# A change to a kernel

A Trainium2 kernel in raw Bass. Each change is traced through the code before it is run; then its result is given, and at the end why.

## The inputs

From the reference program:

~~~python
kernel_name = 'mk_metaformer_d1_conv_nhwc768_r4_41262d'
~~~

The reference program's inputs, by name, type and shape:

~~~text
x: float32 [4, 32, 32, 192]
L0_conv_Wq: float32 [192, 192]
L0_conv_bq: float32 [192]
L0_conv_Wk: float32 [192, 192]
L0_conv_bk: float32 [192]
L0_conv_Wv: float32 [192, 192]
L0_conv_bv: float32 [192]
L0_conv_Wp: float32 [192, 192]
L0_conv_bp: float32 [192]
L0_conv_rel_h: float32 [63, 16]
L0_conv_rel_w: float32 [63, 16]
L0_ffn_w1: float32 [768, 192]
L0_ffn_b1: float32 [768]
L0_ffn_alpha_w1: float32 [768]
L0_ffn_alpha_a1: float32 [192]
L0_ffn_w2: float32 [192, 768]
L0_ffn_b2: float32 [192]
L0_ffn_alpha_w2: float32 [192]
L0_ffn_alpha_a2: float32 [768]
~~~

## The kernel

This version passes the check below. Parts that the changes do not touch are left out, as marked.

~~~python
from contextlib import ExitStack
import concourse.bass as bass
from concourse import mybir
F32 = mybir.dt.float32
F16 = mybir.dt.float16
BF16 = mybir.dt.bfloat16
ALU = mybir.AluOpType
ACT = mybir.ActivationFunctionType
AX_X = mybir.AxisListType.X
P = 128
BATCH, GRID, C = 4, 32, 192
SEQ = GRID * GRID
TOKENS = BATCH * SEQ
NH = 12
HD = C // NH
QUAD = 4
NQUAD = NH // QUAD
# ... lines 18 to 20 left out
HALF = C // 2
GROUP = 512
TILES = GROUP // P
GROUPS = TOKENS // GROUP
HID = 768
# ... lines 26 to 31 stand in the diff
def need(eng, sem, value):
    if not isinstance(value, int) or value > 0:
        eng.wait_ge(sem, value)
class Group:
    def __init__(self, it, s):
        self.it, self.s, self.n = it, s, it * 2 + s
        self.first = isinstance(it, int) and self.n == 0
        self.last = isinstance(it, int) and self.n == GROUPS - 1
    def after(self, k):
        return Group(self.it + (self.s + k) // 2, (self.s + k) % 2)
# ... lines 42 to 50 left out
class Phase:
    def __init__(self, nc, name):
        self.nc, self.name, self.stack = nc, name, ExitStack()
# ... lines 54 to 58 left out
    def sb(self, name, shape, dt):
        return self.stack.enter_context(self.nc.sbuf_tensor(f"{self.name}_{name}", shape, dt))
    def ps(self, name, shape, dt):
        return self.stack.enter_context(self.nc.psum_tensor(f"{self.name}_{name}", shape, dt))
    def sem(self, name):
        return self.stack.enter_context(self.nc.semaphore(f"{self.name}_{name}"))
# ... lines 65 to 72 left out
class Keep:
    def __init__(self, nc, stack, name):
        self.nc, self.stack, self.name = nc, stack, name
    sb, sem = Phase.sb, Phase.sem
class Operands(Keep):
# ... lines 78 to 84 left out
    def __init__(self, nc, stack, kept, qk_dram, v_dram, bias_dram):
        super().__init__(nc, stack, "op")
        self.qk_dram, self.v_dram, self.bias_dram = qk_dram, v_dram, bias_dram
        self.mix_q = [kept] + [self.sb(f"mix_q{i}", [P, self.VARIANTS, QUAD, SEQ], F16) for i in (1, 2)]
        self.mix_k = [self.sb(f"mix_k{i}", [P, QUAD, SEQ], F16) for i in range(3)]
        self.v_u = [self.sb(f"v_u{i}", [P, KT, QUAD, SLOT], F32) for i in range(3)]
        self.ident = self.sb("ident", [P, P], F32)
        self.sum_pick = self.sb("sum_pick", [P, QUAD], F32)
        self.consts, self.const_step, self.hot_out = self.sem("consts"), self.sem("const_step"), self.sem("hot_out")
        self.loaded = [self.sem(f"loaded{i}") for i in range(3)]
        early, late = (m[:, :, :, :].rearrange("p v j t -> p (v j t)") for m in self.mix_q[1:])
        tokens = BATCH * SEQ
        self.q_parts = [early[:, i * tokens:(i + 1) * tokens].rearrange("p (b t) -> p b t", b=BATCH) for i in range(NQUAD)]
        self.row_table = early[:, NQUAD * tokens:NQUAD * tokens + 2 * GRID * P]
# ... lines 99 to 104 stand in the diff
        make_identity(pool, self.ident, const_step, consts)
        pool.memset(sum_pick[:, :], 0.0).then_inc(const_step, 1)
        pool.memset(hot_a[:, :], 0.0).then_inc(const_step, 1)
# ... lines 108 to 120 left out
        for tile, at, n, pattern in marks:
# ... lines 122 to 125 left out
        for i in range(3):
            for part in range(2):
                for at, hot, n in ((self.A_AT + part * BLK, hot_a, BLK), (self.B_AT + part * (BLK - 1), hot_b, BLK - 1)):
                    pool.dma_start(self.mix_k[i][at:at + n, :, :], hot[0:n, :].unsqueeze(1).to_broadcast([n, QUAD, SEQ])).then_inc(self.hot_out, 16)
            pool.dma_start(self.mix_k[i][self.MAX_ROW:P, :, :], ones[:, :].unsqueeze(1).to_broadcast([2, QUAD, SEQ])).then_inc(self.hot_out, 16)
        pool.wait_ge(self.hot_out, 16 * 15)
        pool.nop().then_inc(consts, 1)
    def load_qkv(self, sp, image, i):
        def q_or_k(which, part):
            chunk, half = ((which, i), (2, which))[i == 2]
            src = self.qk_dram[bass.ds(image, 1), chunk, part, half * QC:(half + 1) * QC, :]
            return src.rearrange("b (d j) t -> (b d) (j t)", d=HD)
        for r, part in enumerate((0, 0, 1, 1)):
            src = q_or_k(0, part).unsqueeze(1).to_broadcast([HD, self.VARIANTS, QUAD * SEQ])
            sp.dma_start(self.mix_q[i][r * HD:(r + 1) * HD, :, :, :].rearrange("p v j t -> p v (j t)"), src).then_inc(self.loaded[i], 16)
        for r, part in enumerate((0, 1, 0, 1)):
            sp.dma_start(self.mix_k[i][r * HD:(r + 1) * HD, :, :].rearrange("p j t -> p (j t)"), q_or_k(1, part)).then_inc(self.loaded[i], 16)
        sp.dma_start(self.v_u[i][:, :, :, :].rearrange("p k h e -> p k (h e)"),
                     self.v_dram[bass.ds(image, 1), :, :, i * QUAD * SLOT:(i + 1) * QUAD * SLOT].rearrange("b p k e -> (b p) k e")).then_inc(self.loaded[i], 16)
    def load_bias(self, sp, u, i):
# ... lines 146 to 148 left out
        for part in range(2):
            for at, n, fill in ((self.A_AT + part * BLK, BLK, a_parts), (self.B_AT + part * (BLK - 1), BLK - 1, b_parts)):
                for variant, t, first in fill:
                    src = self.bias_dram[bass.ds(u, 1), part, t, first * QUAD:(first + n) * QUAD, :]
                    src = src.rearrange("u (r j) q -> (u r) (j q)", j=QUAD)
                    if fill is a_parts and variant == 3:
                        sp.dma_start(self.mix_q[i][at:at + n, 3:5, :, :].rearrange("p v j t -> p v (j t)"),
                                     src.unsqueeze(1).to_broadcast([n, 2, QUAD * SEQ])).then_inc(self.loaded[i], 16)
                        continue
                    sp.dma_start(self.mix_q[i][at:at + n, variant, :, :].rearrange("p j t -> p (j t)"), src).then_inc(self.loaded[i], 16)
class FfnInputs(Keep):
    N_PARAMS = 3 + NH
    def __init__(self, nc, stack, area, x, wp, bp, b1, b2, att_dram):
        super().__init__(nc, stack, "fi")
        self.wp, self.bp, self.b1, self.b2, self.att_dram = wp, bp, b1, b2, att_dram
        self.x_v = x.rearrange("(n t p) c -> n p t c", t=TILES, p=P)
        self.wp_sb = self.sb("wp_sb", [P, NQUAD, C], F32)
        area, x_len, att_len = area[:, :, :, :].bitcast(F32).rearrange("p v j t -> p (v j t)"), TILES * C, NQUAD * GROUP
        self.x_in = [area[:, s * x_len:(s + 1) * x_len].rearrange("p (t c) -> p t c", c=C) for s in range(2)]
        self.att = [area[:, 2 * x_len + s * att_len:2 * x_len + (s + 1) * att_len].rearrange("p (g t) -> p g t", t=GROUP) for s in range(2)]
        rest = area[:, 2 * (x_len + att_len):]
        self.bp_row, self.b2_row, self.b1_sb = rest[:, 0:C], rest[:, C:2 * C], rest[:, 2 * C:2 * C + HT]
        self.params_in, self.wp_zeroed = self.sem("params_in"), self.sem("wp_zeroed")
        self.x_loaded = [self.sem(f"x_loaded{s}") for s in range(2)]
        self.att_loaded = [self.sem(f"att_loaded{s}") for s in range(2)]
    def clear(self, pool):
        pool.memset(self.wp_sb[:, :, :], 0.0).then_inc(self.wp_zeroed, 1)
    def load_biases(self, sp):
        for dst, src in ((self.bp_row, self.bp.partition_broadcast(P)), (self.b2_row, self.b2.partition_broadcast(P)), (self.b1_sb, self.b1)):
            sp.dma_start(dst[:, :], src).then_inc(self.params_in, 16)
    def load_wp(self, sp):
        sp.wait_ge(self.wp_zeroed, 1)
        for quad in range(NQUAD):
            for head in range(QUAD):
                r = (quad * QUAD + head) * HD
                sp.dma_start(self.wp_sb[head * SLOT:head * SLOT + HD, quad, :], self.wp[r:r + HD, :]).then_inc(self.params_in, 16)
# ... lines 185 to 193 stand in the diff
        self.own2 = self.sb("own2", [P, P // QUAD, QUAD], F32)
        self.own = self.sb("own", [P, QUAD], F32)
        self.mask_step, self.rel_in, self.own_made = (self.sem(n) for n in ("mask_step", "rel_in", "own_made"))
    def make_mask(self, pool):
        own2, mask_step = self.own2, self.mask_step
        pool.memset(own2[:, :, :], 0.0).then_inc(mask_step, 1)
        pool.wait_ge(mask_step, 1)
        pool.affine_select(out=own2[:, :, :], in_=own2[:, :, :], compare_op=ALU.not_equal, fill=1.0, base=0,
                           pattern=[[-QUAD, P // QUAD], [-1, QUAD]], channel_multiplier=1).then_inc(mask_step, 1)
    def load(self, sp):
        for t, src in enumerate((self.rel_h, self.rel_w)):
            for part in range(2):
                sp.dma_start(self.rel_rows[t][part * QC:(part + 1) * QC, :], src.unsqueeze(1).to_broadcast([HD, QUAD, REL])).then_inc(self.rel_in, 16)
    def make(self, dve):
        own, own2 = self.own, self.own2
        dve.wait_ge(self.mask_step, 2)
        dve.tensor_reduce(own[:, :], own2[:, :, :].rearrange("p a j -> p j a"), AX_X, ALU.add).then_inc(self.own_made, 1)
        dve.wait_ge(self.rel_in, 16 * 4)
# ... lines 212 to 219 stand in the diff
        w_v = ph.sb("w_v", [HALF, 2, C], F32)
        b_qk = ph.sb("b_qk", [P, 3], F32)
        s_qk = ph.sb("s_qk", [P, 3], F32)
# ... lines 223 to 237 stand in the diff
        qk_ps = [ph.ps(f"qk_ps{c}", [P, GROUP], F32) for c in range(3)]
        v_ps = ph.ps("v_ps", [P, TILES, 256], F32)
        weights_in = ph.sem("weights_in")
        zeroed, ident_made, consts_made, pool_consts = (ph.sem(n) for n in ("zeroed", "ident_made", "consts_made", "pool_consts"))
        x_loaded = [ph.sem(f"x_loaded{s}") for s in range(2)]
        stored = [ph.sem(f"stored{s}") for s in range(2)]
        stats_done, aggr_done, eps_done, pow_done = (ph.sem(n) for n in ("stats_done", "aggr_done", "eps_done", "pow_done"))
        newton, xn_done, xt_ready, t_done = (ph.sem(n) for n in ("newton", "xn_done", "xt_ready", "t_done"))
        qk_done, v_done, f32_done, hi_done, lo_done, v_out = (
            ph.sem(n) for n in ("qk_done", "v_done", "f32_done", "hi_done", "lo_done", "v_out"))
# ... lines 248 to 251 left out
        def _(sp):
            def load(g):
                sp.dma_start(x_in[g.s][:, :, :], x_v[bass.ds(g.n, 1), :, :, :].rearrange("n p t c -> (n p) t c")).then_inc(x_loaded[g.s], 16)
# ... lines 255 to 258 left out
            for w, b, at in ((wq, bq, 0), (wk, bk, QC)):
                sp.dma_start(w_qk[:, :, 2, at:at + QC], w[:, P:C].rearrange("(h p) c -> p h c", h=2)).then_inc(weights_in, 16)
                sp.dma_start(b_qk[at:at + QC, 2:3], b[P:C].rearrange("(p o) -> p o", o=1)).then_inc(weights_in, 16)
            for b, q0 in ((bq, 0), (bk, 1)):
                sp.dma_start(b_qk[:, q0:q0 + 1], b[0:P].rearrange("(p o) -> p o", o=1)).then_inc(weights_in, 16)
# ... lines 264 to 269 stand in the diff
                    load(g.after(2))
                image = g.it
                for c in range(3):
# ... lines 273 to 276 left out
                    for half, quad in (((0, 0), (1, 1)), (), ((0, 2),))[c]:
                        for part in range(2):
                            sp.dma_start(ops.q_parts[quad][part * QC:(part + 1) * QC, bass.ds(image, 1), g.s * GROUP:(g.s + 1) * GROUP],
                                         parts[g.s][half * QC:(half + 1) * QC, c, part:part + 1, :]).then_inc(stored[g.s], 16)
# ... lines 281 to 287 left out
        def _(pool):
# ... lines 289 to 298 left out
            tables.make_mask(pool)
            def emit(g):
                if not g.last:
                    inverse_std(g.after(1))
                for c in range(3):
# ... lines 304 to 309 stand in the diff
            def normalise(g):
                x_g, st, mv, rs = x_in[g.s], stats[g.s], meanvar[g.s], rstd[g.s]
# ... lines 312 to 322 left out
                dve.tensor_tensor(r1, r0, r0, ALU.mult).then_inc(newton, 1)
                dve.wait_ge(newton, g.n * 3 + 1)
                dve.scalar_tensor_tensor(out=r2, in0=r1, scalar=-0.5, in1=var_eps[g.s][:, :], op0=ALU.mult, op1=ALU.mult).then_inc(newton, 1)
                dve.wait_ge(newton, g.n * 3 + 2)
                dve.scalar_tensor_tensor(out=r1, in0=r2, scalar=1.5, in1=r0, op0=ALU.add, op1=ALU.mult).then_inc(newton, 1)
# ... lines 328 to 334 left out
            dve.memset(s_qk[:, 1:2], HD ** -0.5).then_inc(consts_made, 1)
            dve.memset(s_qk[QC:P, 2:3], HD ** -0.5).then_inc(consts_made, 1)
# ... lines 337 to 342 stand in the diff
                if not g.last:
                    normalise(g.after(1))
                need(dve, lo_done, (g.n - 1) * 3)
                for c in range(3):
                    dve.wait_ge(qk_done, g.n * 3 + c + 1)
                    dve.tensor_scalar(full[g.s][:, c, :], qk_ps[c][:, :], b_qk[:, c:c + 1], s_qk[:, c:c + 1], ALU.add, ALU.mult).then_inc(f32_done, 1)
                dve.wait_ge(v_done, g.n + 1)
                need(dve, stored[g.s], g.it * (16 * per_group))
                for t in range(TILES):
# ... lines 352 to 359 stand in the diff
                act.wait_ge(t_done, g.n + 1)
                need(act, v_done, g.n - 1)
                act.activation(x_t[g.s][:, :, :], t_ps[0:HALF, :, :], ACT.Copy).then_inc(xt_ready, 1)
            take_turned(FIRST)
            def emit(g):
                need(act, stored[g.s], g.it * (16 * per_group))
                for c in range(3):
                    act.wait_ge(f32_done, g.n * 3 + c + 1)
# ... lines 368 to 373 stand in the diff
            def turn(g):
                pe.wait_ge(xn_done, g.n + 1)
                need(pe, xt_ready, g.n)
# ... lines 377 to 380 left out
            pe.wait_ge(ident_made, 1)
            turn(FIRST)
            pe.wait_ge(weights_in, 16 * n_weights)
            def emit(g):
# ... lines 385 to 392 left out
                need(pe, v_out, g.n)
                for t in range(TILES):
                    for h in range(2):
                        last = pe.matmul(v_ps[:, t, 0:C], x_t[g.s][:, h, t * P:(t + 1) * P], w_v[:, h, :], start=(h == 0), stop=(h == 1))
# ... lines 397 to 447 stand in the diff
                    ops.load_bias(sp, 0, 0)
            sp.wait_ge(stored[0], 32 * NQUAD)
        @block.tensor
        def _(pe):
            for i, (quad, t) in enumerate(work):
# ... lines 453 to 466 stand in the diff
            prep.turn(pe, 1)
        def spots(i, t, ch):
            half, first = divmod(ch * PER, BLK)
            for other in range(2):
                places = []
                for part in range(2):
                    st = stage[i % 2][:, part, :, :].rearrange("p b (R C r c) -> p b R C r c", R=2, C=2, r=BLK)
                    if t == 0:
                        places.append(st[:, :, half, other, first:first + PER, :].rearrange("p b r c -> p r b c"))
                    else:
                        places.append(st[:, :, other, half, :, first:first + PER].rearrange("p b r c -> p c b r"))
                yield b_ps[(i * chunks + ch) % RING][:, :, :, other * BLK:(other + 1) * BLK], places[0], places[1]
# ... lines 479 to 488 stand in the diff
                    act.wait_ge(mm_done, k + 1)
                    for value, hi, lo in spots(i, t, ch):
                        last = act.activation(hi, value, ACT.Copy)
                    last.then_inc(hi_done, 1)
# ... lines 493 to 503 stand in the diff
                    for value, hi, lo in spots(i, t, ch):
                        last = dve.tensor_tensor(lo, value, hi, ALU.subtract)
                    last.then_inc(lo_done, 1)
                if i == 0:
                    prep.scales(dve)
# ... lines 509 to 511 left out
def phase_attention(nc, ops, ffn_in, max_dram, out_dram):
    STEPS = 2 * KT
    LAG = 2
    PRING = 4
    PIECES = QUAD * KT * 2
    PER_STEP = PIECES // STEPS
    LEAD = 3
    RING = 3
    with Phase(nc, "at") as ph:
        mix_q, mix_k, v_u, ident, sum_pick = ops.mix_q, ops.mix_k, ops.v_u, ops.ident, ops.sum_pick
# ... lines 522 to 537 left out
        scores_done, exp_done, pv_done = (ph.sem(n) for n in ("scores_done", "exp_done", "pv_done"))
        piece_done, reduced = ph.sem("piece_done"), ph.sem("reduced")
        max_done, max_turned, neg_hi, neg_done = (ph.sem(n) for n in ("max_done", "max_turned", "neg_hi", "neg_done"))
        o_out, sums_done, inv_done, wide_done, spread_done, norm_done = (
            ph.sem(n) for n in ("o_out", "sums_done", "inv_done", "wide_done", "spread_done", "norm_done"))
        o_stored = [ph.sem(f"o_stored{i}") for i in range(2)]
        block = ph.block()
        class Unit:
            def __init__(self, u, image, static):
                self.u, self.image, self.buf = u, image, static % 3
                self.quad = static % NQUAD
                self.turn = image
                self.first, self.last = isinstance(u, int) and u == 0, isinstance(u, int) and u == UNITS - 1
            def after(self, k):
                static = self.buf + k
                return Unit(self.u + k, self.image + static // 3, static)
# ... lines 554 to 561 left out
        def pieces(n):
            at = PIECES // 2 + (LEAD + n) * PER_STEP
            return list(range(at, at + PER_STEP))
        TURN_AT = {1: STEPS // 2 - LEAD, 0: STEPS - LEAD}
# ... lines 566 to 572 stand in the diff
            def take(*use):
                bank_of[use] = free.pop(0)
# ... lines 575 to 588 stand in the diff
                    if n == SUMS_AT[k]:
                        take("half", 1 - k)
                    if n == SPREAD_AT[k]:
                        free.append(bank_of["half", 1 - k])
# ... lines 593 to 610 left out
        def _(sp):
            def load(unit):
                ops.load_qkv(sp, unit.image, unit.buf)
                ops.load_bias(sp, unit.u, unit.buf)
            def load_max(unit, half):
                sp.wait_ge(neg_done, unit.u * 2 + half + 1)
                sp.dma_start(max_dram[half].rearrange("h r p -> r h p"), neg_max[half][:, :, :]).then_inc(neg_out[half], 16)
                sp.wait_ge(neg_out[half], (unit.u + 1) * 16)
                for variant in range(ops.VARIANTS):
                    sp.dma_start(mix_q[unit.buf][MAX_ROW:P, variant, :, half * GROUP:(half + 1) * GROUP],
                                 max_dram[half].rearrange("h (j t) p -> h j (t p)", j=QUAD)
                                 ).then_inc((max_spread if variant else max_loaded)[half], 16)
            def store(unit, half):
                sp.wait_ge(norm_done, unit.u * 2 + half + 1)
                dst = out_dram[bass.ds(unit.image * 2 + half, 1), :, unit.quad, :].rearrange("n p t -> (n p) t")
                sp.dma_start(dst, o_n[half][:, :]).then_inc(o_stored[half], 16)
            ops.load_qkv(sp, 0, 1)
            sp.wait_ge(ops.last_stored, 32 * NQUAD)
            ops.load_bias(sp, 1, 1)
# ... lines 630 to 641 stand in the diff
            each_unit(sp, emit)
            sp.wait_ge(o_stored[0], 16 * UNITS)
            sp.wait_ge(o_stored[1], 16 * (UNITS - 1))
            ffn_in.load_biases(sp)
            ffn_in.load(sp, FIRST)
# ... lines 647 to 651 left out
        def _(pe):
# ... lines 653 to 668 left out
            def scores(unit, n, j):
                half, kt = n // KT, TILE_ORDER[n % KT]
                pair = j // 2
                step = unit.u * STEPS + n
# ... lines 673 to 679 left out
            def weigh(unit, n):
                half, at = divmod(n, KT)
                kt = TILE_ORDER[at]
                step = unit.u * STEPS + n
                pe.wait_ge(exp_done, step * 2 + 2)
# ... lines 685 to 704 left out
            pe.wait_ge(consts, 3)
            pe.wait_ge(loaded[0], 16 * N_LOADS)
# ... lines 707 to 713 stand in the diff
                for n in range(STEPS):
                    if n % KT == 0:
                        pe.wait_ge(max_loaded[n // KT], (unit.u + 1) * 16)
                    if n % KT == 2:
                        pe.wait_ge(max_spread[n // KT], (unit.u + 1) * (16 * (ops.VARIANTS - 1)))
                    todo = [at for at in pieces(n) if at < PIECES or not unit.last]
                    if PIECES in todo:
                        pe.wait_ge(loaded[nxt.buf], (nxt.turn + 1) * (16 * N_LOADS))
                    for j in range(QUAD):
                        for at in todo[BEFORE[j]:BEFORE[j + 1]]:
# ... lines 724 to 730 stand in the diff
                    if n >= LAG:
                        weigh(unit, n - LAG)
                    elif not unit.first:
                        weigh(unit.after(-1), STEPS + n - LAG)
                    for at in todo[AFTER:]:
# ... lines 736 to 748 left out
        def _(act):
            def exps(unit, n):
                step = unit.u * STEPS + n
                need(act, pv_done, step - PRING + 1)
                for pair in range(2):
                    act.wait_ge(scores_done, step * 2 + pair + 1)
# ... lines 755 to 769 left out
        def _(dve):
# ... lines 771 to 774 left out
            def join_max(unit, half):
                owner = unit if half == 1 else unit.after(1)
                dve.wait_ge(reduced, owner.u * PIECES + (half + 1) * (PIECES // 2))
# ... lines 778 to 780 left out
            def negate(unit, half):
# ... lines 782 to 785 left out
                turned = r_bank("maxima", half)[0:QUAD * TILES, 0:P]
                dve.tensor_scalar(neg_max[half][:, 0, :], turned, -1.0, None, ALU.mult).then_inc(neg_hi, 1)
                dve.wait_ge(neg_hi, count)
                dve.scalar_tensor_tensor(out=neg_max[half][:, 1, :], in0=turned, scalar=-1.0, in1=neg_max[half][:, 0, :],
                                         op0=ALU.mult, op1=ALU.subtract).then_inc(neg_done, 1)
            def invert(unit, half):
# ... lines 792 to 795 left out
                dve.tensor_copy(inv_wide[half][:, :, :], inv[:, :].unsqueeze(2).to_broadcast([P, TILES * QUAD, SLOT])).then_inc(wide_done, 1)
            def normalise(unit, half):
                dve.wait_ge(spread_done, unit.u * 2 + half + 1)
                dve.tensor_tensor(o_n[half][:, :], o_sb[half][:, :], r_bank("half", half)[:, :], ALU.mult).then_inc(norm_done, 1)
            def step_pieces(unit, n):
                turned = [half for half, step in TURN_AT.items() if n == step and (half == 1 or not unit.last)]
                for half in turned:
                    join_max(unit, half)
# ... lines 804 to 810 stand in the diff
                if at == PIECES + PIECES // 2:
# ... lines 812 to 818 stand in the diff
                    step_pieces(unit, n)
                    for half, owner in ((1, None if unit.first else unit.after(-1)), (0, unit)):
# ... lines 821 to 823 left out
                            normalise(owner, half)
            each_unit(dve, emit)
# ... lines 826 to 857 stand in the diff
    def load(self, sp):
        w1, aw1, aa1, w2, aw2, aw2_cols, aa2 = self.dram
        for dst, src in ((self.w1_f[:, :, :], w1.rearrange("(t p) c -> p t c", p=P)), (self.w2_f[:, :, :], w2.rearrange("(h p) c -> p h c", h=2)),
                         (self.aw1_sb[:, :], aw1), (self.aw2_sb[:, :], aw2_cols), (self.s2_row[:, :], aw2.partition_broadcast(P)),
                         (self.aa1_row[:, :], aa1.partition_broadcast(P)), (self.aa2_row[:, :], aa2.partition_broadcast(P))):
            sp.dma_start(dst, src).then_inc(self.params_in, 16)
    def chain(self, dve, ins):
        ins.then_inc(self.chained, 1)
        self.links += 1
        dve.wait_ge(self.chained, self.links)
    def scales(self, dve):
        step, link = self.step, lambda ins: self.chain(dve, ins)
        dve.wait_ge(self.params_in, 16 * 7)
        dve.reciprocal(self.inv_w1[:, :], self.aw1_sb[:, :]).then_inc(self.scaled, 1)
        dve.reciprocal(self.inv_w2[:, :], self.aw2_sb[:, :]).then_inc(self.scaled, 1)
# ... lines 873 to 879 left out
        for at, edge, limit, op in ((0, 10.0, QP, ALU.min), (1, -10.0, QN, ALU.max)):
            link(dve.tensor_scalar(self.bound[:, at:at + 1], self.inv_a2, edge, MAGIC, ALU.mult, ALU.add))
            link(dve.tensor_scalar(self.bound[:, 2 + at:3 + at], self.bound[:, at:at + 1], MAGIC + limit, None, op))
    def quantise(self, pool):
        pool.wait_ge(self.scaled, 2)
        w1 = [(self.w1_f[:, i, :], self.w1_q[:, i, :], self.inv_w1[:, i:i + 1]) for i in range(HT)]
        w2 = [(self.w2_f[:, i, :], self.w2_q[:, i, :], self.inv_w2[:, i:i + 1]) for i in range(2)]
# ... lines 887 to 921 left out
def phase_ffn(nc, ffn_in, wt, out):
    with Phase(nc, "ff") as ph:
        wp_sb, bp_row, b2_row, b1_sb, x_in, att = ffn_in.wp_sb, ffn_in.bp_row, ffn_in.b2_row, ffn_in.b1_sb, ffn_in.x_in, ffn_in.att
        params_in, x_loaded, att_loaded, N_PARAMS = ffn_in.params_in, ffn_in.x_loaded, ffn_in.att_loaded, ffn_in.N_PARAMS
# ... lines 926 to 948 left out
        zeroed, ident_made, pool_consts, magic_made = (ph.sem(n) for n in ("zeroed", "ident_made", "pool_consts", "magic_made"))
# ... lines 950 to 956 left out
        f_done, scaled, res_done = (ph.sem(n) for n in ("f_done", "scaled", "res_done"))
# ... lines 958 to 961 left out
        def _(sp):
            def store(g):
                sp.wait_ge(res_done, g.n + 1)
                sp.dma_start(out_v[bass.ds(g.n, 1), :, :, :].rearrange("n p t c -> (n p) t c"), res[g.s][:, :, :]).then_inc(stored[g.s], 16)
# ... lines 966 to 1020 left out
        def _(dve):
# ... lines 1022 to 1056 left out
            def stage_b(g, hf):
                part = slice(hf * half_h, (hf + 1) * half_h)
# ... lines 1059 to 1086 left out
        def _(act):
            act.wait_ge(magic_made, 1)
            act.wait_ge(params_in, 16 * N_PARAMS)
            def emit(g):
# ... lines 1091 to 1098 left out
                for hf in range(2):
                    part = slice(hf * half_h, (hf + 1) * half_h)
# ... lines 1101 to 1104 left out
        def _(pe):
# ... lines 1106 to 1133 left out
            pe.wait_ge(ident_made, 1)
            pe.wait_ge(params_in, 16 * N_PARAMS)
# ... lines 1136 to 1145 left out
def build(nc, a, out):
    qk_dram = nc.dram_tensor("qk_parts", (BATCH, 3, 2, P, SEQ), F16).ap()
    v_dram = nc.dram_tensor("v_rows", (BATCH, P, KT, NH * SLOT), F32).ap()
    bias_dram = nc.dram_tensor("bias_parts", (UNITS, 2, 2, P, SEQ), F16).ap()
# ... lines 1150 to 1163 stand in the diff
def kernel(**inputs):
    import numpy as _np
    import concourse.bacc as _bacc
# ... lines 1167 to 1192 left out
~~~

## The check

Each version is built for the chip and then run in the instruction-level simulator with its race detector on. The run must end, and the outputs must be finite and agree with the reference within bounds. A version can fail by a data race, a semaphore race, a deadlock, NaN or inf, wrong values, a read of memory that it has not written, or a refusal by the build. The simulator fills memory that was never written with NaN and refuses most reads of bytes that still belong to an earlier tile. The race detector takes semaphore waits and drains, with what follows from them, as order. Queue order serves between TensorE's matmuls and transposes, except in the row-tile case below; on another engine it does not order a compute instruction's write after an earlier compute instruction's read, whatever the distance. It also counts as data races, when nothing orders them, two engines on one PSUM bank and 32-partition quadrant, reads included; two matmuls from different row tiles of one tiling mode into one bank and quadrant; and two Pool instructions in which different Q7 cores both read or both write the same 16 partitions, the cores being counted from each operand's start partition. A wait on an engine's compute instruction covers its earlier compute instructions. Most reads of SBUF or PSUM bytes last written under another tensor's name are refused, padding included.

## Change 1, to the kernel above

~~~diff
--- before.py
+++ after.py
@@ -26,6 +26,8 @@
 HT = HID // P
 KT = SEQ // P
 SLOT = 32
+PER = 8
+CHUNKS = GRID // PER
 BLK = GRID // 2
 MAGIC = 1.5 * 2.0 ** 23
 QN, QP = -8.0, 7.0
@@ -99,6 +101,9 @@
         self.stage = [late[:, i * 2 * tokens:(i + 1) * 2 * tokens].rearrange("p (h b t) -> p h b t", h=2, b=BATCH) for i in range(2)]
         self.parts_area = late[:, 0:12 * GROUP]
         self.spare = late[:, 4 * tokens:].bitcast(F32)
+        first = self.mix_q[0][:, :, :, :].bitcast(F32).rearrange("p v j t -> p (v j t)")
+        self.full_area, first = first[:, 0:6 * GROUP], first[:, 6 * GROUP:]
+        self.diff_area, self.weight_area = first[:, 0:CHUNKS * PER * P], first[:, CHUNKS * PER * P:]
         self.last_stored = self.sem("last_stored")
     def make_consts(self, pool, hot_a, hot_b, ones):
         consts, const_step, sum_pick = self.consts, self.const_step, self.sum_pick
@@ -185,9 +190,15 @@
     def load(self, sp, g):
         sp.dma_start(self.att[g.s][:, :, :], self.att_dram[bass.ds(g.n, 1), :, :, :].rearrange("n p g t -> (n p) g t")).then_inc(self.att_loaded[g.s], 16)
         sp.dma_start(self.x_in[g.s][:, :, :], self.x_v[bass.ds(g.n, 1), :, :, :].rearrange("n p t c -> (n p) t c")).then_inc(self.x_loaded[g.s], 16)
+def first_row(c):
+    return GRID - (c % CHUNKS + 1) * PER
 class RelTables(Keep):
-    def __init__(self, nc, stack, rel_h, rel_w):
+    def __init__(self, nc, stack, ops, rel_h, rel_w):
         super().__init__(nc, stack, "rt")
+        tables = [ops.row_table, self.sb("col_table", [P, 2 * GRID * P], F16)]
+        self.tab = [x[:, :].rearrange("p (h a m) -> p h a m", h=2, a=GRID) for x in tables]
+        self.diff = [ops.diff_area[:, c * PER * P:(c + 1) * PER * P].rearrange("p (n m) -> p n m", m=P) for c in range(CHUNKS)]
+        self.rel_made, self.diff_done, self.tab_hi, self.tab_lo = (self.sem(n) for n in ("rel_made", "diff_done", "tab_hi", "tab_lo"))
         self.rel_h, self.rel_w = rel_h, rel_w
         self.rel = [self.sb(f"rel{t}", [P, REL, QUAD], F32) for t in range(2)]
         self.rel_rows = [self.sb(f"rel_rows{t}", [P, REL], F32) for t in range(2)]
@@ -212,8 +223,27 @@
         dve.wait_ge(self.own_made, 1)
         for t in range(2):
             for head in range(QUAD):
-                dve.tensor_scalar(self.rel[t][:, :, head], self.rel_rows[t][:, :], own[:, head:head + 1], None, ALU.mult)
-def phase_project(nc, x, wq, bq, wk, bk, wv, bv, tables, ops, qk_dram, v_dram):
+                last = dve.tensor_scalar(self.rel[t][:, :, head], self.rel_rows[t][:, :], own[:, head:head + 1], None, ALU.mult)
+        last.then_inc(self.rel_made, 1)
+    def table_part(self, c, part):
+        return self.tab[c // CHUNKS][:, part, first_row(c):first_row(c) + PER, :]
+    def make_diff(self, pool, c):
+        if c == 0:
+            pool.wait_ge(self.rel_made, 1)
+        need(pool, self.tab_lo, c - CHUNKS + 1)
+        rel = self.rel[c // CHUNKS]
+        for n in range(PER):
+            a = first_row(c) + n
+            last = pool.tensor_tensor(out=self.diff[c % CHUNKS][:, n, :].rearrange("p (r h) -> p r h", h=QUAD), in0=rel[:, a:a + GRID, :],
+                                      in1=rel[:, a + GRID - 1:a + GRID, :].to_broadcast([P, GRID, QUAD]), op=ALU.subtract)
+        last.then_inc(self.diff_done, 1)
+    def make_high(self, act, c):
+        act.wait_ge(self.diff_done, c + 1)
+        act.activation(self.table_part(c, 0), self.diff[c % CHUNKS][:, :, :], ACT.Copy).then_inc(self.tab_hi, 1)
+    def make_low(self, dve, c):
+        dve.wait_ge(self.tab_hi, c + 1)
+        dve.tensor_tensor(self.table_part(c, 1), self.diff[c % CHUNKS][:, :, :], self.table_part(c, 0), ALU.subtract).then_inc(self.tab_lo, 1)
+def phase_project(nc, x, wq, bq, wk, bk, wv, bv, tables, ops, prepare, qk_dram, v_dram):
     with Phase(nc, "pr") as ph:
         ident = ph.sb("ident", [P, P], F32)
         w_qk = ph.sb("w_qk", [HALF, 2, 3, P], F32)
@@ -223,15 +253,14 @@
         b_v = ph.sb("b_v", [P, C], F32)
         half_neg = ph.sb("half_neg", [P, TILES], F32)
         eps = ph.sb("eps", [P, TILES], F32)
-        x_in = [ph.sb(f"x_in{s}", [P, TILES, C], F32) for s in range(2)]
-        x_n = [ph.sb(f"x_n{s}", [P, TILES, C], F32) for s in range(2)]
-        x_t = [ph.sb(f"x_t{s}", [HALF, 2, GROUP], F32) for s in range(2)]
+        areas = [m[:, :, :].bitcast(F32).rearrange("p j t -> p (j t)") for m in ops.mix_k]
+        x_in, x_n = ([area[:, s * TILES * C:(s + 1) * TILES * C].rearrange("p (t c) -> p t c", c=C) for s in range(2)] for area in (areas[0], areas[2]))
+        x_t = [areas[1][0:HALF, s * 2 * GROUP:(s + 1) * 2 * GROUP].rearrange("p (h t) -> p h t", h=2) for s in range(2)]
         stats = [ph.sb(f"stats{s}", [P, TILES, 6], F32) for s in range(2)]
         meanvar = [ph.sb(f"meanvar{s}", [P, TILES, 2], F32) for s in range(2)]
         var_eps = [ph.sb(f"var_eps{s}", [P, TILES], F32) for s in range(2)]
         rstd = [ph.sb(f"rstd{s}", [P, 3, TILES], F32) for s in range(2)]
-        early = ops.mix_q[0][:, :, :, :].bitcast(F32).rearrange("p v j t -> p (v j t)")
-        full = [early[:, s * 3 * GROUP:(s + 1) * 3 * GROUP].rearrange("p (c t) -> p c t", c=3) for s in range(2)]
+        full = [ops.full_area[:, s * 3 * GROUP:(s + 1) * 3 * GROUP].rearrange("p (c t) -> p c t", c=3) for s in range(2)]
         parts = [ops.parts_area[:, s * 6 * GROUP:(s + 1) * 6 * GROUP].rearrange("p (c h t) -> p c h t", c=3, h=2) for s in range(2)]
         v_st = [ph.sb(f"v_st{s}", [P, TILES, NH, SLOT], F32) for s in range(2)]
         t_ps = ph.ps("t_ps", [P, 2, GROUP], F32)
@@ -264,6 +293,7 @@
             sp.dma_start(w_v[:, :, :], wv.rearrange("(h p) c -> p h c", h=2)).then_inc(weights_in, 16)
             sp.dma_start(b_v[:, :], bv.partition_broadcast(P)).then_inc(weights_in, 16)
             tables.load(sp)
+            prepare.load(sp)
             def emit(g):
                 if not (g.last or g.after(1).last):
                     sp.wait_ge(xn_done, g.n + 1)
@@ -304,6 +334,8 @@
                     pool.wait_ge(hi_done, g.n * 3 + c + 1)
                     pool.tensor_tensor(out=parts[g.s][:, c, 1, :], in0=full[g.s][:, c, :], in1=parts[g.s][:, c, 0, :],
                                        op=ALU.subtract).then_inc(lo_done, 1)
+                    if isinstance(g.n, int) and 1 <= g.n * 3 + c <= CHUNKS:
+                        tables.make_diff(pool, g.n * 3 + c - 1)
             each_group(pool, emit)
         @block.vector
         def _(dve):
@@ -337,6 +369,7 @@
             for s in range(2):
                 dve.memset(v_st[s][:, :, :, :], 1.0).then_inc(consts_made, 1)
             normalise(FIRST)
+            tables.make(dve)
             dve.wait_ge(weights_in, 16 * n_weights)
             dve.wait_ge(consts_made, 5)
             def emit(g):
@@ -352,8 +385,10 @@
                     last = dve.tensor_tensor(v_st[g.s][:, t, :, 0:HD], v_ps[:, t, 0:C].rearrange("p (h d) -> p h d", d=HD),
                                              b_v[:, :].rearrange("p (h d) -> p h d", d=HD), ALU.add)
                 last.then_inc(v_out, 1)
+                if g.after(1).last:
+                    for c in range(CHUNKS):
+                        tables.make_low(dve, c)
             each_group(dve, emit)
-            tables.make(dve)
         @block.scalar
         def _(act):
             def take_turned(g):
@@ -368,6 +403,9 @@
                     act.activation(parts[g.s][:, c, 0, :], full[g.s][:, c, :], ACT.Copy).then_inc(hi_done, 1)
                     if c == 0 and not g.last:
                         take_turned(g.after(1))
+                if g.after(1).last:
+                    for c in range(CHUNKS):
+                        tables.make_high(act, c)
             each_group(act, emit)
         @block.tensor
         def _(pe):
@@ -397,51 +435,36 @@
                 last.then_inc(v_done, 1)
             each_group(pe, emit)
 def phase_rel_bias(nc, tables, bias_dram, ops, prepare):
-    PER = 8
     RING = 3
     TURN_AFTER = 4
     with Phase(nc, "rb") as ph:
         q_parts = ops.q_parts
-        tab = [ops.row_table, ph.sb("col_table", [P, 2 * GRID * P], F16)]
-        tab = [x[:, :].rearrange("p (h a m) -> p h a m", h=2, a=GRID) for x in tab]
-        diff = [ph.sb(f"diff{i}", [P, PER, GRID, QUAD], F32) for i in range(2)]
         hot_a, hot_b, ones = ph.sb("hot_a", [BLK, SEQ], F16), ph.sb("hot_b", [BLK, SEQ], F16), ph.sb("ones", [2, SEQ], F16)
         stage = ops.stage
         b_ps = [ph.ps(f"b_ps{i}", [P, PER, BATCH, GRID], F32) for i in range(RING)]
         mm_done, hi_done, lo_done = (ph.sem(n) for n in ("mm_done", "hi_done", "lo_done"))
-        diff_done, tab_hi, tab_lo = (ph.sem(n) for n in ("diff_done", "tab_hi", "tab_lo"))
         stored = [ph.sem("stored0"), ops.last_stored]
-        prep = prepare(ph, ops)
+        prep = prepare(ph)
         block = ph.block()
         work = [(quad, t) for quad in range(NQUAD) for t in range(2)]
-        chunks = GRID // PER
-        def first_row(c):
-            return GRID - (c % chunks + 1) * PER
-        def table_part(c, part):
-            return tab[c // chunks][:, part, first_row(c):first_row(c) + PER, :]
+        chunks = CHUNKS
         @block.gpsimd
         def _(pool):
-            for c in range(2 * chunks):
-                need(pool, tab_lo, c - 1)
-                rel = tables.rel[c // chunks]
-                for n in range(PER):
-                    a = first_row(c) + n
-                    last = pool.tensor_tensor(out=diff[c % 2][:, n, :, :], in0=rel[:, a:a + GRID, :],
-                                              in1=rel[:, a + GRID - 1:a + GRID, :].to_broadcast([P, GRID, QUAD]), op=ALU.subtract)
-                last.then_inc(diff_done, 1)
+            for c in range(CHUNKS, 2 * CHUNKS):
+                tables.make_diff(pool, c)
             ops.make_consts(pool, hot_a, hot_b, ones)
             prep.pool(pool)
             prep.quantise(pool)
         @block.sync
         def _(sp):
-            prep.load(sp)
             for i, (quad, t) in enumerate(work):
                 sp.wait_ge(hi_done, (i + 1) * chunks)
                 sp.wait_ge(lo_done, (i + 1) * chunks)
                 for part in range(2):
                     dst = bias_dram.rearrange("(b g) h t r q -> g h t r b q", g=NQUAD)[quad, part, t]
                     sp.dma_start(dst, stage[i % 2][:, part, :, :]).then_inc(stored[i % 2], 16)
-                if i == 3:
+                if i == 2:
+                    sp.wait_ge(prep.quantised, 2)
                     ops.load_qkv(sp, 0, 0)
                     sp.wait_ge(stored[1], 64)
                     sp.wait_ge(stored[0], 64)
@@ -453,14 +476,14 @@
                 q = q_parts[quad][:, :, :].rearrange("p b (R C r c) -> p b R C r c", R=2, C=2, r=BLK)
                 for ch in range(chunks):
                     k = i * chunks + ch
-                    if i < 2:
-                        pe.wait_ge(tab_lo, k + 1)
+                    if i == 1:
+                        pe.wait_ge(tables.tab_lo, k + 1)
                     need(pe, lo_done, k - RING + 1)
                     for j in range(PER):
                         at = ch * PER + j
                         rhs = q[:, :, at // BLK, :, at % BLK, :] if t == 0 else q[:, :, :, at // BLK, :, at % BLK]
                         for part in range(2):
-                            last = pe.matmul(b_ps[k % RING][:, j, :, :], tab[t][:, part, GRID - 1 - at, :], rhs, start=(part == 0), stop=(part == 1))
+                            last = pe.matmul(b_ps[k % RING][:, j, :, :], tables.tab[t][:, part, GRID - 1 - at, :], rhs, start=(part == 0), stop=(part == 1))
                     last.then_inc(mm_done, 1)
                 if i == TURN_AFTER:
                     prep.turn(pe, 0)
@@ -479,10 +502,9 @@
         @block.scalar
         def _(act):
             for i, (quad, t) in enumerate(work):
-                if i < 2:
-                    for c in range(i * chunks, (i + 1) * chunks):
-                        act.wait_ge(diff_done, c + 1)
-                        act.activation(table_part(c, 0), diff[c % 2][:, :, :, :].rearrange("p a r h -> p a (r h)"), ACT.Copy).then_inc(tab_hi, 1)
+                if i == 1:
+                    for c in range(CHUNKS, 2 * CHUNKS):
+                        tables.make_high(act, c)
                 need(act, stored[i % 2], 32 * (i // 2))
                 for ch in range(chunks):
                     k = i * chunks + ch
@@ -493,11 +515,9 @@
         @block.vector
         def _(dve):
             for i, (quad, t) in enumerate(work):
-                if i < 2:
-                    for c in range(i * chunks, (i + 1) * chunks):
-                        dve.wait_ge(tab_hi, c + 1)
-                        dve.tensor_tensor(table_part(c, 1), diff[c % 2][:, :, :, :].rearrange("p a r h -> p a (r h)"), table_part(c, 0),
-                                          ALU.subtract).then_inc(tab_lo, 1)
+                if i == 1:
+                    for c in range(CHUNKS, 2 * CHUNKS):
+                        tables.make_low(dve, c)
                 for ch in range(chunks):
                     k = i * chunks + ch
                     dve.wait_ge(hi_done, k + 1)
@@ -566,7 +586,8 @@
         O_AT = (LAG - 1, KT + LAG - 1)
         SUMS_AT = (O_AT[0] + 1, O_AT[1] + 1)
         SPREAD_AT = (SUMS_AT[0] + 1, SUMS_AT[1] + 1)
-        BEFORE, AFTER = (0, 1, 1, 2, 2), 4
+        TURN_J = 1
+        BEFORE, AFTER = (0, 1, 1, 2, 2), 3
         bank_of, before_of, had = {}, {}, {}
         def assign(lag):
             free = list(range(RING))
@@ -575,14 +596,14 @@
                 before_of[use] = had.get(bank_of[use])
                 had[bank_of[use]] = (use, lag)
             for n in range(STEPS):
-                for at in pieces(n)[:BEFORE[2]]:
+                for at in pieces(n)[:BEFORE[TURN_J + 1]]:
                     take("piece", at)
                     free.append(bank_of["piece", at])
                 for half, step in TURN_AT.items():
                     if n == step:
                         take("maxima", half)
                         free.append(bank_of["maxima", half])
-                for at in pieces(n)[BEFORE[2]:]:
+                for at in pieces(n)[BEFORE[TURN_J + 1]:]:
                     take("piece", at)
                     free.append(bank_of["piece", at])
                 for k in range(2):
@@ -630,12 +651,12 @@
             ffn_in.load_wp(sp)
             load_max(Unit(0, 0, 0), 0)
             def emit(unit):
+                if not unit.first:
+                    store(unit.after(-1), 1)
+                load_max(unit, 1)
                 if not (isinstance(unit.u, int) and unit.u + 2 >= UNITS):
                     need(sp, pv_done, unit.u * STEPS)
                     load(unit.after(2))
-                if not unit.first:
-                    store(unit.after(-1), 1)
-                load_max(unit, 1)
                 store(unit, 0)
                 if not unit.last:
                     load_max(unit.after(1), 0)
@@ -707,7 +728,7 @@
             for at in [at for n in range(STEPS) for at in pieces(n)]:
                 if at >= PIECES:
                     piece(BEFORE_FIRST, at)
-                if at == PIECES + PIECES // 2 + BEFORE[2] - 1:
+                if at == PIECES + PIECES // 2 + BEFORE[TURN_J + 1] - 1:
                     turn(BEFORE_FIRST, 0)
             def emit(unit):
                 nxt = unit.after(1)
@@ -724,7 +745,7 @@
                             piece(unit, at)
                         scores(unit, n, j)
                         for half, step in TURN_AT.items():
-                            if (n, j) == (step, 1) and (half == 1 or not unit.last):
+                            if (n, j) == (step, TURN_J) and (half == 1 or not unit.last):
                                 turn(unit, half)
                     for at in todo[BEFORE[QUAD]:AFTER]:
                         piece(unit, at)
@@ -804,7 +825,7 @@
                 for k, at in enumerate(pieces(n)):
                     if at < PIECES or not unit.last:
                         reduce_piece(unit, at)
-                    if k == BEFORE[2]:
+                    if k == BEFORE[TURN_J + 1]:
                         for half in turned:
                             negate(unit, half)
             for at in [at for n in range(STEPS) for at in pieces(n)]:
@@ -812,7 +833,7 @@
                     join_max(BEFORE_FIRST, 0)
                 if at >= PIECES:
                     reduce_piece(BEFORE_FIRST, at)
-                if at == PIECES + PIECES // 2 + BEFORE[2]:
+                if at == PIECES + PIECES // 2 + BEFORE[TURN_J + 1]:
                     negate(BEFORE_FIRST, 0)
             def emit(unit):
                 for n in range(STEPS):
@@ -826,32 +847,37 @@
             last = Unit(UNITS - 1, BATCH - 1, UNITS - 1)
             invert(last, 1)
             normalise(last, 1)
-class Weights:
-    def __init__(self, stack, nc, w1, aw1, aa1, w2, aw2, aw2_cols, aa2):
-        def sb(name, shape, dt):
-            return stack.enter_context(nc.sbuf_tensor(f"wt_{name}", shape, dt))
+class Weights(Keep):
+    def __init__(self, nc, stack, w1, aw1, aa1, w2, aw2, aw2_cols, aa2):
+        super().__init__(nc, stack, "wt")
         self.dram = (w1, aw1, aa1, w2, aw2, aw2_cols, aa2)
-        self.w1_t = sb("w1_t", [HALF, 2, HID], BF16)
-        self.w2_t = sb("w2_t", [P, HT, C], BF16)
-        self.s1 = sb("s1", [P, HT], F32)
-        self.s2_row = sb("s2_row", [P, C], F32)
-        self.step = sb("step", [P, 6], F32)
-        self.bound = sb("bound", [P, 4], F32)
+        self.w1_t = self.sb("w1_t", [HALF, 2, HID], BF16)
+        self.w2_t = self.sb("w2_t", [P, HT, C], BF16)
+        self.s1 = self.sb("s1", [P, HT], F32)
+        self.s2_row = self.sb("s2_row", [P, C], F32)
+        self.step = self.sb("step", [P, 6], F32)
+        self.bound = self.sb("bound", [P, 4], F32)
         self.inv_a1, self.inv_a2 = self.step[:, 4:5], self.step[:, 5:6]
-    def __call__(self, ph, ops):
-        self.aw1_sb, self.inv_w1 = ph.sb("aw1_sb", [P, HT], F32), ph.sb("inv_w1", [P, HT], F32)
-        self.aw2_sb, self.inv_w2 = ph.sb("aw2_sb", [HALF, 2], F32), ph.sb("inv_w2", [HALF, 2], F32)
-        self.aa1_row, self.aa2_row = ops.spare[:, 2 * HID:2 * HID + C], ph.sb("aa2_row", [P, HID], F32)
-        self.w1_f, self.w2_f = ph.sb("w1_f", [P, HT, C], F32), ops.spare[0:HALF, 0:2 * HID].rearrange("p (h c) -> p h c", h=2)
+        self.zeroed, self.ident_made, self.params_in, self.chained, self.turned, self.copied, self.scaled, self.stepped, self.quantised = (
+            self.sem(n) for n in ("zeroed", "ident_made", "params_in", "chained", "turned", "copied", "scaled", "stepped", "quantised"))
+        self.links = 0
+    def place(self, ops):
+        area, lens = ops.weight_area, (HT * C, HID, C, HT, HT, 2, 2)
+        assert sum(lens) <= area.shape[1]
+        places = []
+        for n in lens:
+            places.append(area[:, 0:n])
+            area = area[:, n:]
+        self.w1_f = places[0].rearrange("p (t c) -> p t c", c=C)
+        self.aa2_row, self.aa1_row, self.aw1_sb, self.inv_w1 = places[1:5]
+        self.aw2_sb, self.inv_w2 = (x[0:HALF, :] for x in places[5:])
+        self.w2_f = ops.spare[0:HALF, 0:2 * HID].rearrange("p (h c) -> p h c", h=2)
         wide1, wide2 = (v[:, :, :, :].bitcast(BF16).rearrange("p k h e -> p (k h e)") for v in ops.v_u[1:])
         self.w1_q = wide1[:, 0:HT * C].rearrange("p (t c) -> p t c", c=C)
         self.w2_q = wide2[0:HALF, 0:2 * HID].rearrange("p (h c) -> p h c", h=2)
+    def __call__(self, ph):
         self.ident = ph.sb("ident", [P, P], BF16)
         self.w_ps = ph.ps("w_ps", [P, 2, 2 * GROUP], BF16)
-        self.zeroed, self.ident_made, self.params_in, self.chained, self.turned, self.copied = (
-            ph.sem(n) for n in ("zeroed", "ident_made", "params_in", "chained", "turned", "copied"))
-        self.scaled, self.stepped, self.quantised = ph.sem("scaled"), ph.sem("stepped"), ph.sem("quantised")
-        self.links = 0
         return self
     def pool(self, pool):
         make_identity(pool, self.ident, self.zeroed, self.ident_made)
@@ -1150,14 +1176,15 @@
     max_dram = nc.dram_tensor("max_rows", (2, 2, QUAD * TILES, P), F16).ap()
     att_dram = nc.dram_tensor("att", (GROUPS, P, NQUAD, GROUP), F32).ap()
     with ExitStack() as kept:
-        weights = Weights(kept, nc, a["w1"], a["alpha_w1"], a["alpha_a1"], a["w2"], a["alpha_w2"], a["alpha_w2_cols"], a["alpha_a2"])
+        weights = Weights(nc, kept, a["w1"], a["alpha_w1"], a["alpha_a1"], a["w2"], a["alpha_w2"], a["alpha_w2_cols"], a["alpha_a2"])
         mix_q0 = kept.enter_context(nc.sbuf_tensor("op_mix_q0", [P, Operands.VARIANTS, QUAD, SEQ], F16))
         ffn_in = FfnInputs(nc, kept, mix_q0, a["x"], a["Wp"], a["bp"], a["b1"], a["b2"], att_dram)
         with ExitStack() as attending:
             ops = Operands(nc, attending, mix_q0, qk_dram, v_dram, bias_dram)
+            weights.place(ops)
             with ExitStack() as relating:
-                tables = RelTables(nc, relating, a["rel_h"], a["rel_w"])
-                phase_project(nc, a["x"], a["Wq"], a["bq"], a["Wk"], a["bk"], a["Wv"], a["bv"], tables, ops, qk_dram, v_dram)
+                tables = RelTables(nc, relating, ops, a["rel_h"], a["rel_w"])
+                phase_project(nc, a["x"], a["Wq"], a["bq"], a["Wk"], a["bk"], a["Wv"], a["bv"], tables, ops, weights, qk_dram, v_dram)
                 phase_rel_bias(nc, tables, bias_dram, ops, weights)
             phase_attention(nc, ops, ffn_in, max_dram, att_dram)
         phase_ffn(nc, ffn_in, weights, out)
~~~

### Trace

1. The hunks in order.
- PER and CHUNKS become module constants (8 and 4).
- Operands splits `mix_q[0]` into `full_area`, `diff_area` and `weight_area`.
- RelTables takes `col_table`, four diff slots, the semaphores `rel_made`, `diff_done`, `tab_hi`, `tab_lo`, and make_diff/make_high/make_low.
- phase_project places `x_in`, `x_n`, `x_t` in `mix_k`, issues `prepare.load(sp)`, and makes row-table chunks 0..3 on Pool, ACT and DVE; `tables.make(dve)` moves earlier.
- phase_rel_bias handles only chunks 4..7, drops its own load, and its SP branch moves from `i == 3` to `i == 2` with an added wait on `prep.quantised`.
- phase_attention gets TURN_J, AFTER 3, and `load(unit.after(2))` after `load_max(unit, 1)`.
- Weights becomes a Keep with long-lived semaphores and `place(ops)`; build follows.

2. Do the carved areas fit? `mix_q[0]` is [128, 5, 4, 1024] F16 (five variants, as `variant == 3` filling `3:5` suggests), or 40960 bytes, so 10240 fp32 per partition. `full_area` takes 6*512 = 3072, diff takes 4*8*128 = 4096, and 3072 remain. Weights needs 6*192 + 768 + 192 + 6 + 6 + 2 + 2 = 2128, so its assert holds. A `mix_k` tile holds 8192 bytes = 2048 fp32: `x_in` and `x_n` use 2*768 = 1536 each, and `x_t` uses 2*1024 = 2048 exactly, on 96 partitions from partition 0. All fit.

3. Do `w2_f` and `parts_area` collide now that the load runs during projection? `parts_area` is f16 elements 0..6143 of `late`; `spare` starts at 4*4096 = 16384 and `w2_f` takes 1536 fp32 of its 2048. `row_table` starts at 12288 of `early`, past the three `q_parts` of 4096 each. They are disjoint.

4. SBUF: projection loses 6144 + 6144 + 8192 = 20480 bytes and gains `col_table`, 2*32*128*2 = 16384. The relation phase also loses its diff buffers and weight staging. There is no growth there to sum.

5. make_diff in projection: does Pool read `rel` before it is written? `if isinstance(g.n, int) and 1 <= g.n * 3 + c <= CHUNKS` gives chunks 0 and 1 at group 0 and chunks 2 and 3 at group 1, provided the left-out each_group unrolls those groups; its lines are not printed. Chunk 0 waits `rel_made` 1, attached to the last DVE tensor_scalar, and a wait on it covers the earlier ones. DVE's make waits `mask_step` 2 and `rel_in` 64; Pool issues make_mask before its groups, and SP issues the loads before its loop. No cycle arises.

6. make_high and make_low run when `g.after(1).last`, so at group 6. ACT waits `diff_done` 1..4, met since group 1. DVE waits `tab_hi` 1..4 from ACT, whose earlier work in group 6 needs `f32_done` and the turned group 7. DVE normalises group 7 at the head of its emit(6), and PE turns it. That closes. `tab_lo` ends at 4.

7. Relation phase, chunks 4..7: Pool needs `tab_lo` 1..4, already reached, and that semaphore follows both readers of the slot being rewritten. ACT waits `diff_done` 5..8, DVE waits `tab_hi` 5..8, and PE at i=1 waits `tab_lo` k+1 = 5..8 for k = 4..7. At ch=0 PE reads rows 31 down to 24, and `first_row(4)` is 24. The indices match.

8. Does loading into `mix_q[0]` destroy live diff or weight data? At i=2 SP has passed `sp.wait_ge(lo_done, (i + 1) * chunks)` = 12. DVE's make_low and prep.scales precede those increments in DVE's stream, so they are covered. Pool's quantise is the reader for which `sp.wait_ge(prep.quantised, 2)` was added; the incrementing lines are left out. The visible waits of Pool's path (`tab_lo`, `hot_out`, `scaled`) need nothing later from SP.

9. The rest of that SP branch, run by hand. `work` has 3*2 = 6 items. Each item issues two DMAs with `.then_inc(stored[i % 2], 16)`, so 32 per item.
- i=0: `stored[0]` heads to 32.
- i=1: `stored[1]` heads to 32.
- i=2: `stored[0]` heads to 64, then the branch runs.
The branch holds `sp.wait_ge(stored[1], 64)` and `sp.wait_ge(stored[0], 64)`. The second can be met. Can the first? `stored[1]` has had only i=1's 32.

10. Is there another source for `stored[1]`? It is `ops.last_stored`. phase_attention waits for it at `32 * NQUAD` = 96, exactly three odd items of 32, so no further increment is budgeted. The next 32 come from i=3, and SP itself issues those DMAs after this wait in the same loop. At the former `i == 3`, both semaphores had 64 in issued DMAs, so the unchanged constants fitted that position, not `i == 2`. SP therefore waits on its own later instruction.

11. Could other engines free it? ACT's i=3 needs `stored[1]` 32 and its i=4 needs `stored[0]` 64, so both proceed. ACT's i=5 needs `stored[1]` 64 and stops too; DVE and PE then starve behind `hi_done` and `lo_done`. None of them increments `stored[1]`. The stall happens on every schedule.

12. Attention, briefly: BEFORE[2] and BEFORE[TURN_J + 1] are the same entry, so the bank assignment is unaltered by that renaming. `load(unit.after(2))` still keeps its `pv_done` wait. AFTER = 3 shifts which pieces PE issues before weigh, in the same list order. This phase comes after the stalled one.

13. Weighing: the space, aliasing and table handshakes hold on the printed lines, with each_group and the quantised increments unseen. The SP wait for 64 on a semaphore that can hold only 32 is certain and comes before any later phase. The expected failure is a hang in phase_rel_bias.

Verdict before the run: it deadlocks (chance of passing: 3 in 100).

### Result

The version deadlocked.

~~~text
DeadlockException: Deadlock detected!
simulate(): machine quiescent with 47 timeline(s) still parked — deadlock:
  core 0 I-1261: parked on SemWait { wait: SyncWait { sync_type: semaphore, id: 121, ant_name: Some("op_last_stored"), wait_mode: sem_ge_imm, wait_value: Some(64), wait_reg: None }, receive_overhead_ns: 0 }
  core 0 I-1702: parked on SemWait { wait: SyncWait { sync_type: semaphore, id: 154, ant_name: Some("rb_lo_done"), wait_mode: sem_ge_imm, wait_value: Some(21), wait_reg: None }, receive_overhead_ns: 29 }
~~~

## Trying a fix

Step 9 of the trace names it: `op_last_stored` is `stored[1]`, and its parked `wait_value` 64 belongs to `sp.wait_ge(stored[1], 64)` at `i == 2`. `rb_lo_done` 21 is another parked wait. `load_bias(sp, 0, 0)` needs quad 0, whose odd item supplies 32.

~~~diff
--- before.py
+++ after.py
@@ -467,5 +467,5 @@
                     sp.wait_ge(prep.quantised, 2)
                     ops.load_qkv(sp, 0, 0)
-                    sp.wait_ge(stored[1], 64)
+                    sp.wait_ge(stored[1], 32)
                     sp.wait_ge(stored[0], 64)
                     ops.load_bias(sp, 0, 0)
~~~

At `i == 2`, `stored[1]` can reach 32 from item 1, and item 3's increments are issued after the wait. Keeping 64 on `stored[0]` counts items 0 and 2 completely, so item 2 cannot stand in for item 0. Unit 0 reads only quad 0, written by items 0 and 1. The patch adds no space. Remaining risks are the unseen `quantised` increments and the attention reordering that the hang hid. Chance of passing: 88 in 100.

The patched version passed the check.

The run confirms that 32 on `stored[1]` frees the branch; it passed in the simulator, the patched version not having been run on a chip. The patch cures the fault and gives up nothing. The 64 kept on `stored[0]` is more than unit 0 needs: ACT's `need(act, stored[i % 2], 32 * (i // 2))` already puts item 0's stores before item 2's, so 32 would do there; 64 also waits for item 2.

## Why change 1 failed

A wait can be met only by increments that its own stream issued before it, or that other streams make, then or later, without needing anything that stands behind the wait. Here each work item gives its semaphore 32, by two `.then_inc(stored[i % 2], 16)`. At `i == 3`, item 3's DMAs stood ahead of the wait and protected it. The parked wait for 21 on `rb_lo_done` fits PE at k = 23, whose `need(pe, lo_done, k - RING + 1)` asks for 23 - 3 + 1 = 21.

A chip would hang too (not run): the Trainium skill's page "Debugging Trainium Hangs" names unsatisfiable semaphore waits as a cause of hangs.

The trace in hindsight. Step 9 decided it, by running the SP loop to item 2. Step 10 excluded another source through `32 * NQUAD` = 96. Step 11 foresaw the stall of the other engines, which agrees with the second parked wait.

Step 5 rested on the left-out each_group, step 8 on the left-out increments of `quantised`, and step 2 took five variants from the slice `3:5`. The patched version passes with these parts unchanged, which settles those doubts as far as the check goes.

To carry over. When a block of waits moves to an earlier loop trip, recount what each semaphore can have received by that trip. A constant that fitted the old trip may need increments which the waiting engine itself issues later.
